# A change to a kernel

A Trainium2 kernel in raw Bass. Each change is traced through the code before it is run; then its result is given, and at the end why.

## The inputs

From the reference program:

~~~python
kernel_name = 'mk_recurrent_d1_jaxref_r4_cfdb0b'
_drawn_inputs = setup_inputs
def setup_inputs(seed: int=0):
    np.random.seed(seed)
    _w = jnp.asarray
    def _L0_attn_setup():
        import jax, jax.numpy as jnp
        import numpy as np
        B, T, D, H = (4, 512, 256, 16)
        HD = D // H
        def l2_norm(x, eps=1e-12):
            return x / jnp.maximum(jnp.linalg.norm(x, axis=-1, keepdims=True), eps)
        key = jax.random.key(seed)
        ks = jax.random.split(key, 11)
        std = 0.02
        w = lambda k, shape: jax.random.normal(k, shape, jnp.float32) * std
        return dict(x=jax.random.normal(ks[0], (B, T, D), jnp.float32), Wq=w(ks[1], (D, D)), Wk=w(ks[2], (D, D)), Wv=w(ks[3], (D, D)), Wgamma=w(ks[4], (D, H)), Wf1=w(ks[5], (D, HD)), Wf2=w(ks[6], (HD, D)), Wog1=w(ks[7], (D, HD)), Wog2=w(ks[8], (HD, D)), norm_w=jnp.ones((D,), jnp.float32), Wo=w(ks[9], (D, D)))
    _L0_attn_in = _L0_attn_setup()
    def _L0_ffn_setup():
        import jax, jax.numpy as jnp
        import numpy as np
        B, S, D = (2, 512, 256)
        E, K, DFF = (8, 2, 4 * 256)
        EPS_GATE = 1e-08
        EPS_LN = 1e-05
        key = jax.random.key(seed)
        ks = jax.random.split(key, 4)
        scaled = lambda k, shape, fan: jax.random.normal(k, shape, jnp.float32) / np.sqrt(fan).astype(np.float32)
        return {'x': jax.random.normal(ks[0], (B, S, D), jnp.float32), 'Wg': scaled(ks[1], (D, E), D), 'bg': jnp.zeros((E,), jnp.float32), 'W1': scaled(ks[2], (E, D, DFF), D), 'b1': jnp.zeros((E, DFF), jnp.float32), 'W2': scaled(ks[3], (E, DFF, D), DFF), 'b2': jnp.zeros((E, D), jnp.float32), 'gamma': jnp.ones((D,), jnp.float32), 'beta': jnp.zeros((D,), jnp.float32)}
    _L0_ffn_in = _L0_ffn_setup()
    _d = {'L0_attn_x': _L0_attn_in['x'], 'L0_attn_Wq': _L0_attn_in['Wq'], 'L0_attn_Wk': _L0_attn_in['Wk'], 'L0_attn_Wv': _L0_attn_in['Wv'], 'L0_attn_Wgamma': _L0_attn_in['Wgamma'], 'L0_attn_Wf1': _L0_attn_in['Wf1'], 'L0_attn_Wf2': _L0_attn_in['Wf2'], 'L0_attn_Wog1': _L0_attn_in['Wog1'], 'L0_attn_Wog2': _L0_attn_in['Wog2'], 'L0_attn_norm_w': _L0_attn_in['norm_w'], 'L0_attn_Wo': _L0_attn_in['Wo'], 'L0_ffn_Wg': _L0_ffn_in['Wg'], 'L0_ffn_bg': _L0_ffn_in['bg'], 'L0_ffn_W1': _L0_ffn_in['W1'], 'L0_ffn_b1': _L0_ffn_in['b1'], 'L0_ffn_W2': _L0_ffn_in['W2'], 'L0_ffn_b2': _L0_ffn_in['b2'], 'L0_ffn_gamma': _L0_ffn_in['gamma'], 'L0_ffn_beta': _L0_ffn_in['beta']}
    _x0 = _d['L0_attn_x']
    _d['L0_attn_x'] = jax.random.normal(jax.random.fold_in(jax.random.key(seed), 1), (8, 512, 256), dtype=_x0.dtype)
    del _x0
    return _d
def setup_inputs(seed=0):
    import zlib
    import numpy as np
    out = dict(_drawn_inputs(seed))
    spreads = {'L0_attn_norm_w': (1.0, 0.2),
     'L0_ffn_bg': (0.0, 0.1),
     'L0_ffn_b1': (0.0, 0.365),
     'L0_ffn_b2': (0.0, 0.1),
     'L0_ffn_gamma': (1.0, 0.2),
     'L0_ffn_beta': (0.0, 0.404)}
    factors = {'L0_attn_Wgamma': 8.0,
     'L0_attn_Wf1': 8.0,
     'L0_attn_Wf2': 8.0,
     'L0_attn_Wog1': 8.0,
     'L0_attn_Wog2': 8.0}
    for name, (base, spread) in spreads.items():
        noise = np.random.default_rng([zlib.crc32(name.encode()), seed]).standard_normal(out[name].shape)
        drawn = base * np.exp(spread * noise) if base else spread * noise
        out[name] = jnp.asarray(drawn.astype(out[name].dtype))
    for name, factor in factors.items():
        out[name] = (out[name] * factor).astype(out[name].dtype)
    return out
~~~

## The kernel

This version passes the check below. Parts that the changes do not touch are left out, as marked.

~~~python
from contextlib import ExitStack
import concourse.bass as bass
from concourse import mybir
F32 = mybir.dt.float32
ALU = mybir.AluOpType
ACT = mybir.ActivationFunctionType
AX = mybir.AxisListType
P = 128
B, T, D = 8, 512, 256
H, HD = 16, 16
E, DFF = 8, 1024
KC = D // P
FC = DFF // P
NT = B * T // P
NTB = T // P
REC = 6 * HD
A_, F_, O_, K_, Q_, V_ = (HD * n for n in range(6))
MT = 256
MH = MT // P
NM = (2 * B * T - E) // MT + E
RING = 16
NP = RING // 2
NCH = T // RING
ROW = HD + 1
CHAIN = 9
EPS = 1e-5
ZR = 3
ZP = P
ZN = NM * MT // (ZP * ZR)
RS = 4
OB = 6
SL = 4
FR = 16
XW = D + 2
HEAD = 4
WOVEN = NCH - 4
LAG = 5
STATS = ((0, 4), (4, 8), (8, 16), (16, 24), (24, 32))
NORMS = tuple((q, q + 4) for q in range(0, NT - 4, 4)) + ((NT - 4, NT - 1), (NT - 1, NT))
GM = 4
YR = 3
SR = 4
RB = 3
GATED = 3
SHARED = 7
LAND0, LAND_STEP = 390.0, 15.9
PAIR_STEP = 3.83
def build(nc, x, wq, wk, wv, wgamma, wf1, wf2, wog1, wog2, norm_w, wo,
          wg, bg, w1, b1, w2, b2, gamma, beta, out):
    ctx = ExitStack()
    with ctx:
        def sb(name, shape):
            return ctx.enter_context(nc.sbuf_tensor(name, shape, F32))
        def ps(name, shape):
            return ctx.enter_context(nc.psum_tensor(name, shape, F32))
        def sem(name):
            return ctx.enter_context(nc.semaphore(name))
        rec_d = nc.dram_tensor("rec_d", [NCH, RING, B, H, REC], F32, kind="Internal").ap()
        xs_d = nc.dram_tensor("xs_d", [NM * MT, XW], F32, kind="Internal").ap()
        y_d = nc.dram_tensor("y_d", [2 * NT * P + ZP * ZR, D], F32, kind="Internal").ap()
        o_d = nc.dram_tensor("o_d", [NCH, RING, B, D], F32, kind="Internal").ap()
        x_acc = sb("x_acc", [P, NT, XW])
        ident = sb("ident", [P, P])
# ... lines 64 to 95 left out
        work = sb("work", [P, 32 * D])
# ... lines 97 to 119 left out
        etab = ctx.enter_context(nc.sbuf_tensor("etab", [P, NM], mybir.dt.int32))
        slot = sb("slot", [P, NT, 2])
        idx = ctx.enter_context(nc.sbuf_tensor("idx", [P, 2 * NT], mybir.dt.uint32))
        ids = ctx.enter_context(nc.sbuf_tensor("ids", [P, 2, MH], mybir.dt.uint32))
# ... lines 124 to 133 left out
        rbh = sb("rbh", [P, RB, RING, REC])
        state = sb("state", [P, SR, HD, HD])
        prod_a = sb("prod_a", [P, NP, 3, HD, ROW])
        prod_q = sb("prod_q", [P, SR, 2, HD, ROW])
# ... lines 138 to 140 left out
        pair = sb("pair", [P, 2, NP])
        obh = sb("obh", [P, OB, RING, HD])
        psA = [ps(f"psA{n}", [P, 512]) for n in range(2)]
        psB = [ps(f"psB{n}", [P, 512]) for n in range(2)]
        psF = [ps(f"psF{n}", [P, 512]) for n in range(2)]
        psT = [ps(f"psT{n}", [P, 512]) for n in range(2)]
        sums = [psF[0], psF[1]]
        home_a = psT[1][:, 0:NP * HD].rearrange("p (n k) -> p n k", n=NP)
        home_u = psB[1][:, 0:4 * HD].rearrange("p (r j v) -> p r j v", r=2, j=2)
        home_o = psB[1][:, 4 * HD:4 * HD + HD * HD].rearrange("p (v k) -> p v k", v=HD)
        oTs = xTs
        sel = gw[:, 0, :, :].rearrange("p t e -> p (t e)")
        b2_flat = b2_sb[:, :, :].rearrange("a e n -> a (e n)")
        f_on = work[:, 0:FR * D].rearrange("p (u d) -> p u d", u=FR)
        fx, f_sg = (work[:, (FR + n * SL) * D:(FR + (n + 1) * SL) * D].rearrange("p (u d) -> p u d", u=SL)
                    for n in range(2))
        s_x = [sem(f"s_x{n}") for n in range(len(STATS))]
# ... lines 158 to 188 left out
        s_recd = [sem(f"s_recd{n}") for n in range(RS)]
# ... lines 190 to 198 left out
        s_sc = sem("s_sc")
# ... lines 200 to 225 left out
        s_pp = sem("s_pp")
        s_prep = sem("s_prep")
        s_chain = sem("s_chain")
        s_dec = sem("s_dec")
        s_q = sem("s_q")
        s_pad = sem("s_pad")
        s_o = sem("s_o")
        s_og = sem("s_og")
        s_od = [sem(f"s_od{n}") for n in range(OB)]
        s_fl = [sem(f"s_fl{n}") for n in range(SL)]
        s_fb = sem("s_fb")
        s_fs = sem("s_fs")
        s_fv = sem("s_fv")
# ... lines 239 to 259 left out
        N_W, N_C = 10, 9
        block = ctx.enter_context(nc.Block())
        def per_tile(eng, step, s=2):
            for n in range(s):
                step(n, n, True, False)
            with eng.Fori(1, NT // s - 1) as turn:
                for u in range(s):
                    step(turn * s + u, u, False, False)
            for n in range(NT - s, NT):
                step(n, n % s, False, True)
        def prepared(c):
            return 8 * min(c + 1, SHARED + 1) + (c >= SHARED) + 3 * max(0, c - SHARED)
        def shared(g):
            return g // NP >= SHARED
        def gate_outputs(eng, c):
            eng.tensor_tensor(obh[:, c % OB, :, :], obh[:, c % OB, :, :], rbh[:, c % RB, :, O_:O_ + HD], ALU.mult)\
                .then_inc(s_og, 1)
        def over_v(row):
            return row.unsqueeze(1).broadcast_to([P, HD, HD])
        def decay_and_read(eng, g):
            n, u = g % NP, g // NP % RB
            wide = [P, 2, HD, HD]
            rows = rbh[:, u, 2 * n:2 * n + 2, :].rearrange("p j c -> p (j c)")[:, F_:2 * REC - F_ + 2 * A_]
            rows = rows.rearrange("p (j c) -> p j c", j=2)[:, :, 0:HD]
            eng.tensor_tensor(prod_a[:, n, 1:3, :, 0:HD], state[:, g % SR, :, :].unsqueeze(1).broadcast_to(wide),
                              rows.unsqueeze(2).broadcast_to(wide), ALU.mult).then_inc(s_dec, 1)
        def read_left(eng, g):
            n, u = (g - 1) % NP, (g - 1) // NP % RB
            eng.tensor_tensor(prod_q[:, g % SR, 0, :, 0:HD], state[:, g % SR, :, :],
                              over_v(rbh[:, u, 2 * n + 1, Q_:Q_ + HD]), ALU.mult).then_inc(s_q, 1)
        def read_found(eng, g):
            n, u = g % NP, g // NP % RB
            eng.tensor_tensor(prod_q[:, g % SR, 1, :, 0:HD], state[:, g % SR, :, :],
                              over_v(rbh[:, u, 2 * n, Q_:Q_ + HD]), ALU.mult).then_inc(s_q, 1)
        def read_both(eng, g):
            n, u = g % NP, g // NP % RB
            wide = [P, 2, HD, HD]
            eng.tensor_tensor(prod_q[:, g % SR, :, :, 0:HD], state[:, g % SR, :, :].unsqueeze(1).broadcast_to(wide),
                              rbh[:, u, 2 * n - 1:2 * n + 1, Q_:Q_ + HD].unsqueeze(2).broadcast_to(wide),
                              ALU.mult).then_inc(s_q, 2)
        @block.sync
        def _(sp):
            def load_x(g):
                for n in range(*STATS[g]):
                    sp.dma_start(x_acc[:, n, 0:D], x_v[n]).then_inc(s_x[g], 16)
# ... lines 305 to 326 left out
            def spill(n):
                u4 = n % RS
                sp.wait_ge(s_rec, n + 1)
                sp.wait_ge(s_f, n + 1)
                sp.wait_ge(s_v, n + 1)
                sp.dma_start(rec_w[n], rec[:, u4, :, :].rearrange("p h c -> p (h c)")).then_inc(s_recd[u4], 16)
            def load_chunk(c, u):
                sp.dma_start(rbh[:, u, :, :], rec_r[c]).then_inc(s_rb[u], 16)
            def store_chunk(c):
                sp.wait_ge(s_og, c + 1)
                sp.dma_start(o_w[c], obh[:, c % OB, :, :]).then_inc(s_od[c % OB], 16)
            def next_chunk(c):
                sp.wait_ge(s_og, c + 1)
                sp.wait_ge(s_recd[(c + RB) % RS], 16 * ((c + RB) // RS + 1))
                load_chunk(c + RB, c % RB)
# ... lines 342 to 358 left out
            def fetch(n):
                sp.wait_ge(s_od[n % OB], 16 * (n // OB + 1))
                if n >= FR:
                    sp.wait_ge(s_oT, n - FR + 1)
                if n >= SL:
                    sp.wait_ge(s_fb, n - SL + 1)
                sp.dma_start(f_on[:, n % FR, :], o_r[n]).then_inc(s_fl[n % SL], 16)
            def fetch_x(n):
                if n >= SL:
                    sp.wait_ge(s_out[n % SL], 16 * (n // SL))
                sp.dma_start(fx[:, n % SL, :], x_v[n]).then_inc(s_xl[n % SL], 16)
            def store(n):
                sp.wait_ge(s_res, n + 1)
                sp.dma_start(out_v[n], fx[:, n % SL, :]).then_inc(s_out[n % SL], 16)
# ... lines 373 to 396 left out
        def _(pool):
# ... lines 398 to 416 left out
            def scales(g):
                lo, hi = STATS[g]
                pool.wait_ge(s_var, g + 1)
                pool.tensor_tensor(rstd[:, lo:hi], var[:, lo:hi], neghalf[:, lo:hi], ALU.pow).then_inc(s_pr, 1)
                pool.wait_ge(s_pr, g + 1)
                pool.tensor_tensor(shift[:, lo:hi], nmean[:, lo:hi], rstd[:, lo:hi], ALU.mult).then_inc(s_rstd, hi - lo)
# ... lines 423 to 446 left out
            def scatter(n, c):
                pool.indirect_dma_start(xs_d, bass.IndirectOffsetOnAxis(idx[:, 2 * n + c:2 * n + c + 1], 0),
                                        x_acc[:, n, :], None).then_inc(s_sc, 16)
            for n in range(NT):
                scatter(n, 0)
            pool.wait_ge(s_sc, 16 * NT)
            pool.tensor_copy(x_acc[:, :, D], gs[:, 4, :]).then_inc(s_idx, 1)
            pool.tensor_scalar(x_acc[:, :, D + 1], x_acc[:, :, D + 1], float(NT * P), None, ALU.add).then_inc(s_idx, 1)
            pool.wait_ge(s_idx, 3)
            for n in range(NT):
                scatter(n, 1)
            pool.wait_ge(s_sc, 32 * NT)
            def number(t):
                v = t % 2
                pool.wait_ge(s_xg[v], 16 * (t // 2 + 1))
                if t >= 2:
                    pool.wait_ge(s_yd[v], 16 * MH * (t // 2))
                pool.tensor_copy(ids[:, v, :], xg[v][:, :, D + 1]).then_inc(s_ids, 1)
            def land(t, q):
                v = t % 2
                pool.wait_ge(s_ids, t + 1)
                if t >= 1:
                    pool.wait_ge(s_yd[1 - v], 16 * MH * ((t + 1) // 2))
                if t >= 2:
                    pool.wait_ge(s_yd[v], 16 * MH * (t // 2))
                pool.wait_ge(s_ys, t * MH + (q + 3))
                pool.indirect_dma_start(y_d, bass.IndirectOffsetOnAxis(ids[:, v, q:q + 1], 0),
                                        ysb[v][:, q, :], None).then_inc(s_yd[v], 16)
            def spreads(j):
                lo, hi = 2 * j, 2 * j + 2
# ... lines 477 to 480 left out
                pool.wait_ge(s_yp, 2 * j + 2)
                pool.wait_ge(s_ynm, j + 1)
                pool.tensor_tensor(ysh[:, lo:hi], ynm[:, lo:hi], yrs[:, lo:hi], ALU.mult).then_inc(s_yr, 1)
            def products(g):
                c, n = g // NP, g % NP
                pool.wait_ge(s_chain, g * CHAIN + 1)
                if n == 0 and c == SHARED:
                    pool.wait_ge(s_prep, prepared(c))
                if n == 0 and c > SHARED:
                    pool.wait_ge(s_pp, 3 * (c - SHARED))
                decay_and_read(pool, g)
                pool.wait_ge(s_o, 2 * (g - SR) + 1)
                if n == 0:
                    read_left(pool, g)
                    read_found(pool, g)
                else:
                    read_both(pool, g)
            def out_scales(q):
                lo, hi = NORMS[q]
                pool.wait_ge(s_fv, q + 1)
                pool.tensor_tensor(rstd[:, lo:hi], var[:, lo:hi], neghalf[:, lo:hi], ALU.pow).then_inc(s_fp, 1)
                pool.wait_ge(s_fp, q + 1)
                pool.tensor_tensor(shift[:, lo:hi], nmean[:, lo:hi], rstd[:, lo:hi], ALU.mult).then_inc(s_fr, hi - lo)
            def sum_up(n):
                pool.wait_ge(s_xl[n % SL], 16 * (n // SL + 1))
                pool.wait_ge(s_sgm, n + 1)
                pool.tensor_tensor(fx[:, n % SL, :], fx[:, n % SL, :], f_sg[:, n % SL, :], ALU.add).then_inc(s_res, 1)
            def prepare_part(c, part):
                u, done = c % RB, 3 * (c - SHARED - 1)
                rows = rbh[:, u, :, :].rearrange("p (n j) c -> p n (j c)", j=2)
                wide = [P, NP, 2, HD]
                def both(column):
                    return rows[:, :, column:column + HD].unsqueeze(2).broadcast_to(wide)
                qa = rows[:, :, Q_:2 * REC - Q_].rearrange("p n (s w) -> p n s w", s=2)[:, :, :, 0:HD]
                fk = rows[:, :, F_:2 * K_ - F_].rearrange("p n (s w) -> p n s w", s=2)[:, :, :, 0:HD]
                if part == 0:
                    pool.wait_ge(s_rb[u], c // RB * 16 + 16)
                    pool.tensor_tensor(cross.rearrange("p s n k -> p n s k"), qa, both(K_), ALU.mult).then_inc(s_pp, 1)
                if part == 1:
                    pool.wait_ge(s_pp, done + 1)
                    pool.tensor_tensor(qa, qa, both(F_), ALU.mult).then_inc(s_pp, 1)
                if part == 2:
                    pool.wait_ge(s_pp, done + 2)
                    pool.tensor_tensor(fk, fk, both(REC + F_), ALU.mult).then_inc(s_pp, 1)
            number(0)
            landed = 0
            for g in range(SHARED * NP, T // 2):
                products(g)
                ready = LAND0 + landed // MH * LAND_STEP
                if landed < NM * MH and (g - SHARED * NP) * PAIR_STEP + LAND0 >= ready or g >= WOVEN * NP - 1:
                    while landed < NM * MH:
                        t, q = divmod(landed, MH)
                        land(t, q)
                        if q == 0 and t + 1 < NM:
                            number(t + 1)
                        landed += 1
                        if g < WOVEN * NP - 1:
                            break
                if g % NP == GATED and g // NP > SHARED:
                    pool.wait_ge(s_o, g // NP * RING)
                    gate_outputs(pool, g // NP - 1)
                if 4 <= g % NP < 7 and g // NP + 1 < NCH:
                    prepare_part(g // NP + 1, g % NP - 4)
                s = g - WOVEN * NP
                if s >= 0:
                    for q, (lo, hi) in enumerate(NORMS):
                        if s == hi:
                            out_scales(q)
# ... lines 549 to 558 left out
            def normal(n):
                act.wait_ge(s_rstd, n + 1)
                act.activation(x_acc[:, n, 0:D], x_acc[:, n, 0:D], ACT.Identity, bias=shift[:, bass.ds(n, 1)],
                               scale=rstd[:, bass.ds(n, 1)]).then_inc(s_xn, 1)
            def turned(n, u, first):
                act.wait_ge(s_T, n + 1)
                if not first:
                    act.wait_ge(s_L, n - 1)
                    act.wait_ge(s_Bp, n - 1)
                act.activation(xTs[u][:, :, :], psT[u][:, 0:D].rearrange("p (c t) -> p c t", c=KC), ACT.Copy)\
                    .then_inc(s_xTs, 1)
            def heads(row):
                return row.rearrange("p (h c) -> p h c", h=H)
# ... lines 572 to 618 left out
            def expert_of(t):
                return act.value_load(etab[0:1, bass.ds(t, 1)], min_val=0, max_val=E - 1)
            def load_w1(e, v):
                act.dma_start(w1_sb[v][:, :, :], w1_v[e]).then_inc(s_w1d[v], 16)
            def load_w2(e, v):
                act.dma_start(w2_sb[v][:, :, :], w2_v[e]).then_inc(s_w2d[v], 16)
            def load_rows(t, v):
                act.dma_start(xg[v][:, :, :], xs_v[t]).then_inc(s_xg[v], 16)
            def turn_rows(t, v):
                act.wait_ge(s_xgT, t + 1)
                act.activation(xgT[:, :, :], psT[0][:, :].rearrange("p (c t) -> p c t", c=KC), ACT.Copy).then_inc(s_xgs, 1)
# ... lines 630 to 668 left out
            def load_y(g):
                for c in range(2):
                    act.dma_start(yab[:, g % YR, c, :, :], y_v[c, g]).then_inc(s_yl[g % YR], 16)
            def summed(n):
                return sums[n // 2 % 2][:, n % 2 * D:(n % 2 + 1) * D]
# ... lines 674 to 686 left out
            def normed(j):
                act.wait_ge(s_yr, j + 1)
                for n in range(2 * j, 2 * j + 2):
                    if j >= GM:
                        act.wait_ge(s_yT, j - GM + 1)
                    act.activation(yn[:, n % (2 * GM), :], summed(n), ACT.Identity, bias=ysh[:, n:n + 1],
                                   scale=yrs[:, n:n + 1]).then_inc(s_yn, 1)
            def silu_g(j):
                act.wait_ge(s_yT, j + 1)
                if j >= 2:
                    act.wait_ge(s_gB, j - 1)
                for c in range(KC):
                    act.activation(gT[:, j % 2, c, :], psT[0][:, c * 2 * P:(c + 1) * 2 * P], ACT.Silu,
                                   bias=gb[:, 1, c:c + 1], scale=gb[:, 0, c:c + 1]).then_inc(s_gT, 1)
            def turned_back(j):
                act.wait_ge(s_gB, j + 1)
                act.activation(x_acc[:, 2 * j:2 * j + 2, 0:D], psB[0][:, :].rearrange("p (n d) -> p n d", n=2), ACT.Copy)\
                    .then_inc(s_g2, 2)
            def out_normed(n):
                act.wait_ge(s_fr, n + 1)
                act.activation(f_on[:, n % FR, :], f_on[:, n % FR, :], ACT.Identity, bias=shift[:, n:n + 1],
                               scale=rstd[:, n:n + 1]).then_inc(s_on, 1)
            def out_turned(n):
                act.wait_ge(s_oT, n + 1)
                if n >= 2:
                    act.wait_ge(s_s, n - 1)
                act.activation(oTs[n % 2][:, :, :], psT[0][:, 0:D].rearrange("p (c t) -> p c t", c=KC), ACT.Copy)\
                    .then_inc(s_oTs, 1)
# ... lines 715 to 734 left out
        def _(pe):
            def turn(n, u, first):
                pe.wait_ge(s_xn, n + 1)
                if not first:
                    pe.wait_ge(s_t1, n - 1)
                for c in range(KC):
                    mm = pe.transpose(psT[u][:, c * P:(c + 1) * P], x_acc[:, n, c * P:(c + 1) * P], ident[:, :])
                mm.then_inc(s_T, 1)
# ... lines 743 to 780 left out
            def turn_rows(t, v, nth):
                pe.wait_ge(s_xg[v], nth * 16 + 16)
                for c in range(KC):
                    for q in range(MH):
                        mm = pe.transpose(psT[0][:, c * MT + q * P:c * MT + (q + 1) * P],
                                          xg[v][:, q, c * P:(c + 1) * P], ident[:, :])
                mm.then_inc(s_xgT, 1)
            def expert_tile(t, v, nth, last):
                pe.wait_ge(s_w1d[v], nth * 16 + 16)
                pe.wait_ge(s_w2d[v], nth * 16 + 16)
                pe.wait_ge(s_xgs, t + 1)
                for m in range(FC):
# ... lines 793 to 797 left out
                    if m % 2 == 1:
                        mm.then_inc(s_h, 1)
                if not last:
                    turn_rows(t + 1, 1 - v, nth + v)
                e = pe.value_load(etab[0:1, bass.ds(t, 1)], min_val=0, max_val=E - 1)
                for q in range(MH):
                    pe.wait_ge(s_ys, t * MH + (q + 1))
                    for m in range(FC):
                        if q == 0:
                            pe.wait_ge(s_hb, t * FC + (m + 5))
                        pe.matmul(psF[q][:, 0:D], hT[:, m, q * P:(q + 1) * P], w2_sb[v][:, m, :],
                                  start=(m == 0), stop=False)
                    pe.matmul(psF[q][:, 0:D], ones[0:1, :], b2_flat[:, bass.ds(e * D, D)], start=False, stop=True)\
                        .then_inc(s_y, 1)
            turn_rows(0, 0, 0)
            with pe.Fori(0, (NM - 1) // 2) as tp:
                for v in range(2):
                    expert_tile(tp * 2 + v, v, tp, False)
            expert_tile(NM - 1, 0, (NM - 1) // 2, True)
            def add_experts(j):
                g = j // 2
                pe.wait_ge(s_yl[g % YR], 32 * (g // YR + 1))
                if j >= 2:
                    pe.wait_ge(s_yn, 2 * (j - 1))
                for n in range(2 * j, 2 * j + 2):
                    for c in range(2):
                        mm = pe.matmul(sums[j % 2][:, n % 2 * D:(n % 2 + 1) * D], ident[:, :], yab[:, g % YR, c, n % GM, :],
                                       start=(c == 0), stop=(c == 1))
                mm.then_inc(s_yab, 1)
            def turn_y(j):
                pe.wait_ge(s_yn, 2 * j + 2)
# ... lines 829 to 832 left out
                for c in range(KC):
                    for n in range(2 * j, 2 * j + 2):
                        mm = pe.transpose(psT[0][:, (2 * c + n % 2) * P:(2 * c + n % 2 + 1) * P],
                                          yn[:, n % (2 * GM), c * P:(c + 1) * P], ident[:, :])
                mm.then_inc(s_yT, 1)
            def turn_back(j):
                pe.wait_ge(s_gT, KC * (j + 1))
# ... lines 840 to 872 left out
        def _(dve):
# ... lines 874 to 896 left out
            def heads(row):
                return row.rearrange("p (h c) -> p h c", h=H)
            def sides(row):
                return row.rearrange("p (s h c) -> p h s c", s=2, h=H)
            def silu(n):
                u, u4 = n % 2, n % RS
                dve.wait_ge(s_sg, n + 1)
                if n >= RS:
                    dve.wait_ge(s_recd[u4], (n // RS) * 16)
                dve.tensor_tensor(rec[:, u4, :, K_:K_ + 2 * HD].rearrange("p h (s c) -> p h s c", s=2), sides(psA[u][:, :]),
                                  sides(sg[:, u, :]), ALU.mult).then_inc(s_kq, 1)
# ... lines 908 to 915 left out
            def scale_k(n):
                u, u4 = n % 2, n % RS
                dve.wait_ge(s_ng, n + 1)
                dve.tensor_tensor(rec[:, u4, :, K_:K_ + HD], rec[:, u4, :, K_:K_ + HD],
                                  rinv[:, u, :].unsqueeze(2).broadcast_to([P, H, HD]), ALU.mult).then_inc(s_kn, 1)
            def scale_a(n):
                u, u4 = n % 2, n % RS
                dve.wait_ge(s_kn, n + 1)
                dve.wait_ge(s_fg, n + 1)
                dve.scalar_tensor_tensor(out=rec[:, u4, :, A_:A_ + HD], in0=rec[:, u4, :, K_:K_ + HD], scalar=-1.0,
                                         in1=heads(f2[:, u, :]), op0=ALU.mult, op1=ALU.mult).then_inc(s_rec, 1)
            def route():
                wide = [P, NT, E]
                def over_e(v):
                    return gs[:, v, :].unsqueeze(2).broadcast_to(wide)
                rank = down8[:, :].unsqueeze(1).broadcast_to(wide)
                done = [0]
                def link(ins):
                    ins.then_inc(s_dG, 1)
                    done[0] += 1
                    dve.wait_ge(s_dG, done[0])
                ex, pr, m1, rest_, m2 = (gw[:, i, :, :] for i in range(5))
                dve.wait_ge(s_lg, NT)
                dve.wait_ge(s_id, 9)
                link(dve.tensor_reduce(gs[:, 0, :], logits[:, :, :], AX.X, ALU.max))
                dve.tensor_tensor(ex, logits[:, :, :], over_e(0), ALU.subtract).then_inc(s_gt, 1)
                dve.wait_ge(s_exp, 1)
                link(dve.tensor_reduce(gs[:, 1, :], ex, AX.X, ALU.add))
                link(dve.reciprocal(gs[:, 1, :], gs[:, 1, :]))
                link(dve.tensor_tensor(pr, ex, over_e(1), ALU.mult))
                def largest(values, top, at, mask):
                    link(dve.tensor_reduce(gs[:, top, :], values, AX.X, ALU.max))
                    link(dve.tensor_tensor(mask, values, over_e(top), ALU.is_equal))
                    link(dve.tensor_tensor(mask, mask, rank, ALU.mult))
                    link(dve.tensor_reduce(gs[:, at, :], mask, AX.X, ALU.max))
                    link(dve.tensor_tensor(mask, rank, over_e(at), ALU.is_equal))
                largest(pr, 2, 3, m1)
                link(dve.scalar_tensor_tensor(out=rest_.rearrange("p t e -> p (t e)"), in0=m1.rearrange("p t e -> p (t e)"),
                                              scalar=-2.0, in1=pr.rearrange("p t e -> p (t e)"), op0=ALU.mult, op1=ALU.add))
                largest(rest_, 4, 5, m2)
                dve.tensor_tensor(sel.rearrange("p (t e) -> p t e", e=E), m1, m2, ALU.add).then_inc(s_sel, 1)
                link(dve.tensor_tensor(gs[:, 0, :], gs[:, 2, :], gs[:, 4, :], ALU.add))
                link(dve.tensor_scalar(gs[:, 0, :], gs[:, 0, :], 1e-8, None, ALU.add))
                link(dve.reciprocal(gs[:, 0, :], gs[:, 0, :]))
                link(dve.tensor_tensor(gs[:, 4, :], gs[:, 4, :], gs[:, 0, :], ALU.mult))
                dve.wait_ge(s_xn, NT)
                dve.tensor_tensor(x_acc[:, :, D], gs[:, 2, :], gs[:, 0, :], ALU.mult).then_inc(s_gate1, 1)
                dve.wait_ge(s_cnt, 2)
                link(dve.tensor_copy(tot[:, :, :], psT[1][:, 0:NT * E].rearrange("p (t e) -> p t e", e=E)))
                for e in range(E):
                    link(dve.tensor_tensor_scan(cum[:, :, e], ones[:, 0:NT], tot[:, :, e], 0.0, ALU.mult, ALU.add))
                link(dve.tensor_tensor(cmp16[:, :, :], cum[:, NT - 1, :].unsqueeze(2).broadcast_to([P, E, B * T // MT]),
                                       thr[:, :].unsqueeze(1).broadcast_to([P, E, B * T // MT]), ALU.is_gt))
                link(dve.tensor_reduce(nte[:, 0, :], cmp16[:, :, :], AX.X, ALU.add))
                link(dve.tensor_tensor_scan(nte[:, 1, :], ones[:, 0:E], nte[:, 0, :], 0.0, ALU.mult, ALU.add))
                link(dve.tensor_tensor(nte[:, 2, :], nte[:, 1, :], nte[:, 0, :], ALU.subtract))
                link(dve.tensor_scalar(nte[:, 2, :], nte[:, 2, :], float(MT), None, ALU.mult))
                link(dve.tensor_tensor(cum[:, :, :], cum[:, :, :], tot[:, :, :], ALU.subtract))
                link(dve.tensor_tensor(cum[:, :, :], cum[:, :, :], psT[0][:, 0:NT * E].rearrange("p (t e) -> p t e", e=E), ALU.add))
                link(dve.tensor_tensor(cum[:, :, :], cum[:, :, :], nte[:, 2, :].unsqueeze(1).broadcast_to(wide), ALU.add))
                for c, mask in enumerate((m1, m2)):
                    link(dve.tensor_tensor(mask, mask, cum[:, :, :], ALU.mult))
                    link(dve.tensor_reduce(slot[:, :, c], mask, AX.X, ALU.add))
                across = [P, NM, E - 1]
                link(dve.tensor_tensor(cmpt[:, :, :], tidx[:, :].unsqueeze(2).broadcast_to(across),
                                       nte[:, 1, 0:E - 1].unsqueeze(1).broadcast_to(across), ALU.is_ge))
                link(dve.tensor_reduce(etab_f[:, :], cmpt[:, :, :], AX.X, ALU.add))
                dve.tensor_copy(etab[:, :], etab_f[:, :]).then_inc(s_slot, 2)
            def out_stats(n):
                dve.wait_ge(s_fl[n % SL], 16 * (n // SL + 1))
                dve.bn_stats(stats[:, n, :], f_on[:, n % FR, :]).then_inc(s_fb, 1)
            def out_spread(q):
                lo, hi = NORMS[q]
                dve.wait_ge(s_fb, hi)
                spread(lo, hi, s_fs, 6 * q)
                dve.tensor_scalar(var[:, lo:hi], lt[:, 2, 0:hi - lo], 1.0 / D, EPS, ALU.mult, ALU.add).then_inc(s_fv, 1)
            def gated(n):
                dve.wait_ge(s_s, n + 1)
                dve.wait_ge(s_g2, n + 1)
                if n >= SL:
                    dve.wait_ge(s_res, n - SL + 1)
                dve.tensor_tensor(f_sg[:, n % SL, :], psA[n % 2][:, 0:D], x_acc[:, n, 0:D], ALU.mult).then_inc(s_sgm, 1)
            def prepare(c, u):
# ... lines 999 to 1001 left out
                first = prepared(c - 1)
                dve.tensor_tensor(cross[:, 1, :, :], a2, k1, ALU.mult).then_inc(s_prep, 1)
                dve.tensor_tensor(cross[:, 0, :, :], q1, k1, ALU.mult).then_inc(s_prep, 1)
                dve.tensor_copy(prod_a[:, :, 0:3:2, :, HD], tok[:, :, :, V_:V_ + HD]).then_inc(s_prep, 1)
                dve.wait_ge(s_prep, first + 2)
                dve.tensor_tensor(a2, a2, f1, ALU.mult).then_inc(s_prep, 1)
                dve.tensor_tensor(q1, q1, f1, ALU.mult).then_inc(s_prep, 1)
                dve.tensor_tensor(k1, k1, f2_, ALU.mult).then_inc(s_prep, 1)
                dve.tensor_reduce(pair[:, :, :], cross[:, :, :, :], AX.X, ALU.add).then_inc(s_prep, 1)
                dve.wait_ge(s_prep, first + 6)
                dve.tensor_tensor(f1, f1, f2_, ALU.mult).then_inc(s_prep, 1)
                if c >= SHARED:
                    dve.tensor_copy(home_a, a1).then_inc(s_prep, 1)
                dve.wait_ge(s_prep, prepared(c))
            def prepared_rows(c, u):
                dve.wait_ge(s_pp, 3 * (c - SHARED))
                dve.wait_ge(s_chain, c * NP * CHAIN)
                tok = rbh[:, u, :, :].rearrange("p (n j) c -> p n j c", j=2)
                dve.tensor_copy(prod_a[:, :, 0:3:2, :, HD], tok[:, :, :, V_:V_ + HD]).then_inc(s_prep, 1)
                dve.tensor_copy(home_a, tok[:, :, 0, A_:A_ + HD]).then_inc(s_prep, 1)
                dve.tensor_reduce(pair[:, :, :], cross[:, :, :, :], AX.X, ALU.add).then_inc(s_prep, 1)
                dve.wait_ge(s_prep, prepared(c))
            def over_k(row):
                return row.unsqueeze(2).broadcast_to([P, HD, HD])
            def sum_row(g, side):
                row = 2 * g - 1 + side
                c = row // RING
                dve.wait_ge(s_q, min(2 * g + 1, T))
                dve.wait_ge(s_chain, min(g + 1, T // 2) * CHAIN)
                if row % RING == 0 and c >= OB:
                    dve.wait_ge(s_od[c % OB], c // OB * 16)
                dve.tensor_reduce(obh[:, c % OB, row % RING, :], prod_q[:, g % SR, side, :, :], AX.X, ALU.add).then_inc(s_o, 1)
            def two_steps(g, tile=None):
                n, u, par = g % NP, g // NP % RB, g % 2
                old, new = state[:, g % SR, :, :], state[:, (g + 1) % SR, :, :]
                u1, u2 = ubuf[:, par, 0, :], ubuf[:, par, 1, :]
                decayed = prod_a[:, n, 1, :, 0:HD]
                done = g * CHAIN + 1
                if tile is not None and tile < NT:
                    silu(tile)
                dve.wait_ge(s_chain, done)
                dve.tensor_tensor(prod_a[:, n, 0:3:2, :, 0:HD], old.unsqueeze(1).broadcast_to([P, 2, HD, HD]),
                                  rbh[:, u, 2 * n:2 * n + 2, A_:A_ + HD].unsqueeze(2).broadcast_to([P, 2, HD, HD]),
                                  ALU.mult).then_inc(s_chain, 1)
                dve.tensor_tensor(decayed, old, over_v(rbh[:, u, 2 * n, F_:F_ + HD]), ALU.mult).then_inc(s_dec, 1)
                dve.wait_ge(s_chain, done + 1)
                dve.tensor_reduce(ubuf[:, par, :, :], prod_a[:, n, 0:3:2, :, :], AX.X, ALU.add).then_inc(s_chain, 1)
                if g > 0:
                    read_left(dve, g)
                if g > 2:
                    sum_row(g - 2, 0)
                dve.wait_ge(s_chain, done + 2)
                dve.scalar_tensor_tensor(out=u2, in0=u1, scalar=pair[:, 1, n:n + 1], in1=u2, op0=ALU.mult, op1=ALU.add)\
                    .then_inc(s_chain, 1)
                dve.tensor_tensor(outer[:, 0, :, :], over_v(rbh[:, u, 2 * n, K_:K_ + HD]), over_k(u1), ALU.mult).then_inc(s_chain, 1)
                dve.wait_ge(s_chain, done + 3)
                dve.tensor_tensor(outer[:, 1, :, :], over_v(rbh[:, u, 2 * n + 1, K_:K_ + HD]), over_k(u2), ALU.mult)\
                    .then_inc(s_chain, 1)
                if tile is not None:
                    scale_k(tile - 1)
                    if tile < NT:
                        square_sums(tile)
                dve.wait_ge(s_chain, done + 4)
                dve.wait_ge(s_dec, g + 1)
                dve.tensor_tensor(decayed, decayed, outer[:, 0, :, :], ALU.add).then_inc(s_chain, 1)
                read_found(dve, g)
                dve.tensor_scalar(prod_q[:, g % SR, 1, :, HD], u1, pair[:, 0, n:n + 1], None, ALU.mult).then_inc(s_chain, 1)
                if tile is not None:
                    scale_a(tile - 1)
                dve.wait_ge(s_chain, done + 6)
                dve.tensor_tensor(new, decayed, outer[:, 1, :, :], ALU.add).then_inc(s_chain, 2)
                if g > 1:
                    sum_row(g - 2, 1)
            def two_shared_steps(g, out_tile=None):
                n, u, par = g % NP, g // NP % RB, g % 2
                old, new = state[:, g % SR, :, :], state[:, (g + 1) % SR, :, :]
                u1, u2, raw = home_u[:, par, 0, :], home_u[:, par, 1, :], ubuf[:, par, 1, :]
                done = g * CHAIN + 1
                dve.wait_ge(s_chain, done)
                dve.tensor_tensor(prod_a[:, n, 0, :, 0:HD], old, over_v(home_a[:, n, :]), ALU.mult).then_inc(s_chain, 1)
                sum_row(g - 2, 0)
                dve.wait_ge(s_chain, done + 1)
                dve.tensor_reduce(u1, prod_a[:, n, 0, :, :], AX.X, ALU.add).then_inc(s_chain, 1)
                sum_row(g - 2, 1)
                dve.wait_ge(s_chain, done + 2)
                dve.tensor_tensor(home_o, over_v(rbh[:, u, 2 * n, K_:K_ + HD]), over_k(u1), ALU.mult).then_inc(s_chain, 1)
                dve.wait_ge(s_dec, g + 1)
                dve.tensor_reduce(raw, prod_a[:, n, 2, :, :], AX.X, ALU.add).then_inc(s_chain, 1)
                dve.tensor_scalar(prod_q[:, g % SR, 1, :, HD], u1, pair[:, 0, n:n + 1], None, ALU.mult).then_inc(s_chain, 1)
                dve.wait_ge(s_chain, done + 4)
                dve.scalar_tensor_tensor(out=u2, in0=u1, scalar=pair[:, 1, n:n + 1], in1=raw, op0=ALU.mult, op1=ALU.add)\
                    .then_inc(s_chain, 1)
                dve.wait_ge(s_chain, done + 3)
                dve.tensor_tensor(home_o, prod_a[:, n, 1, :, 0:HD], home_o, ALU.add).then_inc(s_chain, 1)
                dve.wait_ge(s_chain, done + 6)
                dve.tensor_tensor(outer[:, 1, :, :], over_v(rbh[:, u, 2 * n + 1, K_:K_ + HD]), over_k(u2), ALU.mult)\
                    .then_inc(s_chain, 1)
                if out_tile is not None and out_tile < NT - 1:
                    out_stats(out_tile)
                dve.wait_ge(s_chain, done + 8)
                dve.tensor_tensor(new, home_o, outer[:, 1, :, :], ALU.add).then_inc(s_chain, 1)
                if out_tile is not None and out_tile >= LAG:
                    gated(out_tile - LAG)
                for q, (lo, hi) in enumerate(NORMS):
                    if out_tile is not None and out_tile == hi - 1 and hi < NT:
                        out_spread(q)
            def chunk(c, u, slots=None, outs=None):
                dve.wait_ge(s_rb[u], c // RB * 16 + 16)
                if c == SHARED:
                    dve.wait_ge(s_v, NT)
                    dve.wait_ge(s_gam, NT)
                if c <= SHARED:
                    prepare(c, u)
                else:
                    prepared_rows(c, u)
                for n in range(NP):
                    if slots is not None and slots + n == NT + 1:
                        route()
                    if n == GATED and 0 < c <= SHARED:
                        dve.wait_ge(s_o, c * RING)
                        gate_outputs(dve, c - 1)
                    if shared(c * NP + n):
                        two_shared_steps(c * NP + n, outs + n if outs is not None else None)
                    else:
                        two_steps(c * NP + n, slots + n if slots is not None and slots + n <= NT else None)
            in_stats(0)
            in_stats(1)
            dve.wait_ge(s_w, 16 * N_W)
# ... lines 1130 to 1137 left out
            for r in range(SR):
                dve.memset(prod_q[:, r, 0, :, HD], 0.0).then_inc(s_pad, 1)
            dve.memset(state[:, 0, :, :], 0.0).then_inc(s_chain, 1)
            dve.wait_ge(s_pad, SR)
            for c in range(NCH):
                chunk(c, c % RB, HEAD + c * NP if c < 4 else None, (c - WOVEN) * NP if c >= WOVEN else None)
            dve.wait_ge(s_chain, T // 2 * CHAIN + 1)
            read_left(dve, T // 2)
            for g in (T // 2 - 2, T // 2 - 1):
                for side in range(2):
                    sum_row(g, side)
            sum_row(T // 2, 0)
            dve.wait_ge(s_o, NCH * RING)
            gate_outputs(dve, NCH - 1)
            for n in range((NCH - WOVEN) * NP - LAG, NT - 1):
                gated(n)
            out_stats(NT - 1)
            out_spread(len(NORMS) - 1)
            gated(NT - 1)
_INS = ['L0_attn_x', 'L0_attn_Wq', 'L0_attn_Wk', 'L0_attn_Wv', 'L0_attn_Wgamma', 'L0_attn_Wf1', 'L0_attn_Wf2',
        'L0_attn_Wog1', 'L0_attn_Wog2', 'L0_attn_norm_w', 'L0_attn_Wo', 'L0_ffn_Wg', 'L0_ffn_bg', 'L0_ffn_W1',
        'L0_ffn_b1', 'L0_ffn_W2', 'L0_ffn_b2', 'L0_ffn_gamma', 'L0_ffn_beta']
_OUTS = [((B, T, D), 'float32')]
def kernel(**inputs):
# ... lines 1162 to 1167 left out
    for name in _INS:
        a = _np.ascontiguousarray(inputs[name])
        arrays[f"in_{name}_dram"] = a
        args.append(nc.dram_tensor(f"in_{name}_dram", a.shape, _mybir.dt.from_np(a.dtype), kind="ExternalInput").ap())
    for i, (shape, dtype) in enumerate(_OUTS):
        dt = _mybir.dt.from_np(_np.dtype(dtype))
        args.append(nc.dram_tensor(f"out_{i}_dram", shape, dt, kind="ExternalOutput").ap())
# ... lines 1175 to 1179 left out
~~~

## The check

Each version is built for the chip and then run in the instruction-level simulator with its race detector on. The run must end, and the outputs must be finite and agree with the reference within bounds. A version can fail by a data race, a semaphore race, a deadlock, NaN or inf, wrong values, a read of memory that it has not written, or a refusal by the build. The simulator fills memory that was never written with NaN and refuses most reads of bytes that still belong to an earlier tile. The race detector takes semaphore waits and drains, with what follows from them, as order. Queue order serves between TensorE's matmuls and transposes, except in the row-tile case below; on another engine it does not order a compute instruction's write after an earlier compute instruction's read, whatever the distance. It also counts as data races, when nothing orders them, two engines on one PSUM bank and 32-partition quadrant, reads included; two matmuls from different row tiles of one tiling mode into one bank and quadrant; and two Pool instructions in which different Q7 cores both read or both write the same 16 partitions, the cores being counted from each operand's start partition. A wait on an engine's compute instruction covers its earlier compute instructions. Most reads of SBUF or PSUM bytes last written under another tensor's name are refused, padding included.

## Change 1, to the kernel above

~~~diff
--- before.py
+++ after.py
@@ -42,7 +42,11 @@
 SR = 4
 RB = 3
 GATED = 3
+LATER = 6
 SHARED = 7
+SWITCH = 53
+SUMS = 32, 48
+SUMMED = range(2 * SUMS[0], 2 * SUMS[1] - 1)
 LAND0, LAND_STEP = 390.0, 15.9
 PAIR_STEP = 3.83
 def build(nc, x, wq, wk, wv, wgamma, wf1, wf2, wog1, wog2, norm_w, wo,
@@ -146,8 +150,10 @@
         psT = [ps(f"psT{n}", [P, 512]) for n in range(2)]
         sums = [psF[0], psF[1]]
         home_a = psT[1][:, 0:NP * HD].rearrange("p (n k) -> p n k", n=NP)
+        q_sums = psF[0][:, :].rearrange("p (r v) -> p r v", v=HD)
         home_u = psB[1][:, 0:4 * HD].rearrange("p (r j v) -> p r j v", r=2, j=2)
         home_o = psB[1][:, 4 * HD:4 * HD + HD * HD].rearrange("p (v k) -> p v k", v=HD)
+        q_rows = work[:, 32 * D - RING * HD * ROW:32 * D].rearrange("p (r v k) -> p r v k", r=RING, v=HD)
         oTs = xTs
         sel = gw[:, 0, :, :].rearrange("p t e -> p (t e)")
         b2_flat = b2_sb[:, :, :].rearrange("a e n -> a (e n)")
@@ -229,6 +235,7 @@
         s_dec = sem("s_dec")
         s_q = sem("s_q")
         s_pad = sem("s_pad")
+        s_ro = sem("s_ro")
         s_o = sem("s_o")
         s_og = sem("s_og")
         s_od = [sem(f"s_od{n}") for n in range(OB)]
@@ -268,12 +275,25 @@
             for n in range(NT - s, NT):
                 step(n, n % s, False, True)
         def prepared(c):
-            return 8 * min(c + 1, SHARED + 1) + (c >= SHARED) + 3 * max(0, c - SHARED)
+            return 8 * min(c + 1, SHARED + 1) + (c >= SHARED - 1) + (c >= SHARED) + 3 * max(0, c - SHARED)
         def shared(g):
-            return g // NP >= SHARED
+            return g >= SWITCH
+        def read_rows(g):
+            if SUMS[0] <= g < SUMS[1]:
+                return q_rows[:, 2 * g % RING:2 * g % RING + 2, :, :]
+            return prod_q[:, g % SR, :, :, :]
+        def summed(row):
+            return row + 1 - max(0, min(row + 1 - SUMMED.start, len(SUMMED)))
         def gate_outputs(eng, c):
-            eng.tensor_tensor(obh[:, c % OB, :, :], obh[:, c % OB, :, :], rbh[:, c % RB, :, O_:O_ + HD], ALU.mult)\
-                .then_inc(s_og, 1)
+            given = max(0, min(RING, SUMMED.stop - c * RING)) if SUMMED.start <= c * RING else 0
+            if given > 0:
+                at = c * RING - 2 * SUMS[0] + 1
+                ins = eng.tensor_tensor(obh[:, c % OB, 0:given, :], q_sums[:, at:at + given, :],
+                                        rbh[:, c % RB, 0:given, O_:O_ + HD], ALU.mult)
+            if given < RING:
+                ins = eng.tensor_tensor(obh[:, c % OB, given:, :], obh[:, c % OB, given:, :],
+                                        rbh[:, c % RB, given:, O_:O_ + HD], ALU.mult)
+            ins.then_inc(s_og, 1)
         def over_v(row):
             return row.unsqueeze(1).broadcast_to([P, HD, HD])
         def decay_and_read(eng, g):
@@ -285,11 +305,11 @@
                               rows.unsqueeze(2).broadcast_to(wide), ALU.mult).then_inc(s_dec, 1)
         def read_left(eng, g):
             n, u = (g - 1) % NP, (g - 1) // NP % RB
-            eng.tensor_tensor(prod_q[:, g % SR, 0, :, 0:HD], state[:, g % SR, :, :],
+            eng.tensor_tensor(read_rows(g)[:, 0, :, 0:HD], state[:, g % SR, :, :],
                               over_v(rbh[:, u, 2 * n + 1, Q_:Q_ + HD]), ALU.mult).then_inc(s_q, 1)
         def read_found(eng, g):
             n, u = g % NP, g // NP % RB
-            eng.tensor_tensor(prod_q[:, g % SR, 1, :, 0:HD], state[:, g % SR, :, :],
+            eng.tensor_tensor(read_rows(g)[:, 1, :, 0:HD], state[:, g % SR, :, :],
                               over_v(rbh[:, u, 2 * n, Q_:Q_ + HD]), ALU.mult).then_inc(s_q, 1)
         def read_both(eng, g):
             n, u = g % NP, g // NP % RB
@@ -455,7 +475,6 @@
             pool.wait_ge(s_idx, 3)
             for n in range(NT):
                 scatter(n, 1)
-            pool.wait_ge(s_sc, 32 * NT)
             def number(t):
                 v = t % 2
                 pool.wait_ge(s_xg[v], 16 * (t // 2 + 1))
@@ -484,12 +503,14 @@
             def products(g):
                 c, n = g // NP, g % NP
                 pool.wait_ge(s_chain, g * CHAIN + 1)
+                if g == SWITCH:
+                    pool.wait_ge(s_prep, prepared(c))
                 if n == 0 and c == SHARED:
                     pool.wait_ge(s_prep, prepared(c))
                 if n == 0 and c > SHARED:
                     pool.wait_ge(s_pp, 3 * (c - SHARED))
                 decay_and_read(pool, g)
-                pool.wait_ge(s_o, 2 * (g - SR) + 1)
+                pool.wait_ge(s_o, summed(2 * (g - SR)))
                 if n == 0:
                     read_left(pool, g)
                     read_found(pool, g)
@@ -522,12 +543,13 @@
                 if part == 2:
                     pool.wait_ge(s_pp, done + 2)
                     pool.tensor_tensor(fk, fk, both(REC + F_), ALU.mult).then_inc(s_pp, 1)
-            number(0)
             landed = 0
-            for g in range(SHARED * NP, T // 2):
+            for g in range(SWITCH, T // 2):
                 products(g)
+                if g == SHARED * NP:
+                    number(0)
                 ready = LAND0 + landed // MH * LAND_STEP
-                if landed < NM * MH and (g - SHARED * NP) * PAIR_STEP + LAND0 >= ready or g >= WOVEN * NP - 1:
+                if landed < NM * MH and g > SHARED * NP and (g - SHARED * NP) * PAIR_STEP + LAND0 >= ready or g >= WOVEN * NP - 1:
                     while landed < NM * MH:
                         t, q = divmod(landed, MH)
                         land(t, q)
@@ -537,9 +559,9 @@
                         if g < WOVEN * NP - 1:
                             break
                 if g % NP == GATED and g // NP > SHARED:
-                    pool.wait_ge(s_o, g // NP * RING)
+                    pool.wait_ge(s_o, summed(g // NP * RING - 1))
                     gate_outputs(pool, g // NP - 1)
-                if 4 <= g % NP < 7 and g // NP + 1 < NCH:
+                if 4 <= g % NP < 7 and SHARED < g // NP + 1 < NCH:
                     prepare_part(g // NP + 1, g % NP - 4)
                 s = g - WOVEN * NP
                 if s >= 0:
@@ -809,6 +831,18 @@
                                   start=(m == 0), stop=False)
                     pe.matmul(psF[q][:, 0:D], ones[0:1, :], b2_flat[:, bass.ds(e * D, D)], start=False, stop=True)\
                         .then_inc(s_y, 1)
+            for m in range(SUMS[0] // 4, SUMS[1] // 4):
+                at = (4 * m - SUMS[0]) * 2
+                pe.wait_ge(s_chain, (4 * m + 4) * CHAIN + 1)
+                pe.wait_ge(s_q, 2 * (4 * m + 3) + 1)
+                for c in range(SHARED - 1):
+                    if SUMS[0] < (c + 1) * NP and (c + 1) * NP + LATER < 4 * m + 4 and SUMMED.stop > c * RING:
+                        pe.wait_ge(s_og, c + 1)
+                for k in range(ROW):
+                    mm = pe.matmul(q_sums[:, at:at + NP, :], ident[:, :], q_rows[:, 8 * m % RING:8 * m % RING + NP, :, k],
+                                   start=(k == 0), stop=(k == ROW - 1))
+                mm.then_inc(s_ro, 1)
+            pe.wait_ge(s_og, (SUMMED.stop - 1) // RING + 1)
             turn_rows(0, 0, 0)
             with pe.Fori(0, (NM - 1) // 2) as tp:
                 for v in range(2):
@@ -1010,7 +1044,7 @@
                 dve.tensor_reduce(pair[:, :, :], cross[:, :, :, :], AX.X, ALU.add).then_inc(s_prep, 1)
                 dve.wait_ge(s_prep, first + 6)
                 dve.tensor_tensor(f1, f1, f2_, ALU.mult).then_inc(s_prep, 1)
-                if c >= SHARED:
+                if c >= SHARED - 1:
                     dve.tensor_copy(home_a, a1).then_inc(s_prep, 1)
                 dve.wait_ge(s_prep, prepared(c))
             def prepared_rows(c, u):
@@ -1025,12 +1059,14 @@
                 return row.unsqueeze(2).broadcast_to([P, HD, HD])
             def sum_row(g, side):
                 row = 2 * g - 1 + side
+                if row in SUMMED:
+                    return
                 c = row // RING
                 dve.wait_ge(s_q, min(2 * g + 1, T))
                 dve.wait_ge(s_chain, min(g + 1, T // 2) * CHAIN)
                 if row % RING == 0 and c >= OB:
                     dve.wait_ge(s_od[c % OB], c // OB * 16)
-                dve.tensor_reduce(obh[:, c % OB, row % RING, :], prod_q[:, g % SR, side, :, :], AX.X, ALU.add).then_inc(s_o, 1)
+                dve.tensor_reduce(obh[:, c % OB, row % RING, :], read_rows(g)[:, side, :, :], AX.X, ALU.add).then_inc(s_o, 1)
             def two_steps(g, tile=None):
                 n, u, par = g % NP, g // NP % RB, g % 2
                 old, new = state[:, g % SR, :, :], state[:, (g + 1) % SR, :, :]
@@ -1044,6 +1080,8 @@
                                   rbh[:, u, 2 * n:2 * n + 2, A_:A_ + HD].unsqueeze(2).broadcast_to([P, 2, HD, HD]),
                                   ALU.mult).then_inc(s_chain, 1)
                 dve.tensor_tensor(decayed, old, over_v(rbh[:, u, 2 * n, F_:F_ + HD]), ALU.mult).then_inc(s_dec, 1)
+                if SUMS[0] + NP <= g < SUMS[1] and g % 4 == 0:
+                    dve.wait_ge(s_ro, (g - NP - SUMS[0]) // 4 + 1)
                 dve.wait_ge(s_chain, done + 1)
                 dve.tensor_reduce(ubuf[:, par, :, :], prod_a[:, n, 0:3:2, :, :], AX.X, ALU.add).then_inc(s_chain, 1)
                 if g > 0:
@@ -1064,12 +1102,15 @@
                 dve.wait_ge(s_chain, done + 4)
                 dve.wait_ge(s_dec, g + 1)
                 dve.tensor_tensor(decayed, decayed, outer[:, 0, :, :], ALU.add).then_inc(s_chain, 1)
-                read_found(dve, g)
-                dve.tensor_scalar(prod_q[:, g % SR, 1, :, HD], u1, pair[:, 0, n:n + 1], None, ALU.mult).then_inc(s_chain, 1)
+                if g - 2 not in range(*SUMS):
+                    read_found(dve, g)
+                dve.tensor_scalar(read_rows(g)[:, 1, :, HD], u1, pair[:, 0, n:n + 1], None, ALU.mult).then_inc(s_chain, 1)
                 if tile is not None:
                     scale_a(tile - 1)
                 dve.wait_ge(s_chain, done + 6)
                 dve.tensor_tensor(new, decayed, outer[:, 1, :, :], ALU.add).then_inc(s_chain, 2)
+                if g - 2 in range(*SUMS):
+                    read_found(dve, g)
                 if g > 1:
                     sum_row(g - 2, 1)
             def two_shared_steps(g, out_tile=None):
@@ -1107,7 +1148,7 @@
                         out_spread(q)
             def chunk(c, u, slots=None, outs=None):
                 dve.wait_ge(s_rb[u], c // RB * 16 + 16)
-                if c == SHARED:
+                if c == SHARED - 1:
                     dve.wait_ge(s_v, NT)
                     dve.wait_ge(s_gam, NT)
                 if c <= SHARED:
@@ -1117,9 +1158,16 @@
                 for n in range(NP):
                     if slots is not None and slots + n == NT + 1:
                         route()
-                    if n == GATED and 0 < c <= SHARED:
-                        dve.wait_ge(s_o, c * RING)
+                    if 0 < c <= SHARED and n == (LATER if (c - 1) * RING in SUMMED else GATED):
+                        dve.wait_ge(s_o, summed(c * RING - 1))
+                        if (c - 1) * RING in SUMMED:
+                            dve.wait_ge(s_ro, (min(c * RING, SUMMED.stop) - SUMMED.start) // 8 + (c * RING < SUMMED.stop))
                         gate_outputs(dve, c - 1)
+                    if c * NP + n == SUMS[0]:
+                        for r in range(RS):
+                            dve.wait_ge(s_recd[r], 16 * (NT // RS))
+                        dve.memset(q_rows[:, 0::2, :, HD], 0.0).then_inc(s_pad, 1)
+                        dve.wait_ge(s_pad, SR + 1)
                     if shared(c * NP + n):
                         two_shared_steps(c * NP + n, outs + n if outs is not None else None)
                     else:
~~~

### Trace

1. Hunks in order.
   - Constants `LATER = 6`, `SWITCH = 53`, `SUMS = 32, 48`, `SUMMED = range(64, 95)`.
   - New views `q_sums` (whole bank psF[0], 32 rows of 16) and `q_rows` (`work` columns 3840 to 8191).
   - New semaphore `s_ro`.
   - `prepared`, `shared`, `read_rows`, `summed` and `gate_outputs` are altered or added.
   - `read_left` and `read_found` write through `read_rows`.
   - Pool: the final `s_sc` wait goes, products start at g=53, `number(0)` moves to g=56, and the waits on `s_o` use `summed`.
   - PE: a new loop for m=8..11, then a wait on `s_og`.
   - DVE: `home_a` from chunk 6, `sum_row` skips SUMMED rows, new `s_ro` waits, a moved `read_found`, a later gating, and a pad memset at g=32.

2. Do the `s_prep` counts agree? `prepared(5)`=48. Chunk 6 makes eight increments plus the `home_a` copy, so 57, and `prepared(6)`=56+1=57. Chunk 7 makes nine: 66 = 64+1+1. Chunk 8 adds three: 69. All agree. At g=53 Pool waits for 57, which covers the rbh rows and the pads.

3. Are the earlier psT[1] and psB[1] uses sound? `route()` runs where 4+8c+n=33, so g=29, and it reads psT[1] before `home_a` at g=48. The `s_v` and `s_gam` waits moved to c=6 along with it. The projection lines are partly left out, so nothing is held against the change here.

4. Layout of `q_rows`. g=32 uses slots 0 and 1, g=39 uses 14 and 15, and g=40 returns to slot 0. Sixteen rows of 272 fill 4352 columns, ending at 8192. PE m=8 reads slots 0..7 and m=9 reads 8..15. Side-0 pads are set by `dve.memset(q_rows[:, 0::2, :, HD], 0.0)`, and side-1 pads by the tensor_scalar counted on `s_chain`. PE waits for `(4m+4)*CHAIN+1` and for `s_q` 2(4m+3)+1. For m=8 these are 325 and 71. After pair g, `s_q` is 2g+1, so both products are covered.

5. Reuse of the slots: g=40 waits for `s_ro` 1 and g=44 for 2, both before `read_left`. Slots 0..7 belong to m=8 and 8..15 to m=9, so those waits suffice.

6. The skipped `sum_row` also drops its `s_q` waits. Could `new` at g overwrite state[g-3] under an unfinished `read_found(g-3)`? That read now follows `new(g-3)`, and at g-2 the wait for `done + 1` covers an instruction issued later on DVE. The state write is ordered.

7. PE into psF[0]. `at` is 0, 8, 16, 24 for m=8..11, each with eight rows. Index i holds row 63+i. `start=(k == 0)` clears bits over the bank, but, as the Trainium skill's PSUM page states, not data. Earlier groups are already finished, so they keep their sums. The fp32 views and the identity operand are legal.

8. Gating of chunk 4, at c=5, n=6 (g=46). `s_o` needs summed(79)=80-16=64, which is rows 0..63. `s_ro` needs (80-64)//8+1=3. Rows 64..79 are indices 1..16, made by m=8, 9, 10. Three is exact. PE m=11 waits for `s_og` 5, because 40+6<48, so PE writes nothing in the bank during this read.

9. Gating of chunk 5, at c=6, n=6 (g=54). `given` = min(16, 95-80) = 15 and `at` = 17, so DVE reads indices 17..31. Those come from m=10 (16..23) and m=11 (24..31), so four increments are needed. The wait is `(min(c * RING, SUMMED.stop) - SUMMED.start) // 8 + (c * RING < SUMMED.stop)` = (95-64)//8 + (96<95) = 3+0 = 3. The fourth group is not waited for.

10. Does another path order m=11 before that read?
    - The DVE waits on `s_ro` in `two_steps` ask for 1 and 2 only.
    - After m=11 PE meets `pe.wait_ge(s_og, 6)`, whose sixth increment is this gating itself, so no later PE work can carry the order.
    - Pool's `s_dec` at g=53 rests on `s_chain` and `s_prep`; neither follows m=11.
    - The sync engine's chunk loads wait for `s_og` and `s_recd`.

    PE may start m=11 once the chain reaches 433, near g=48, and usually ends before g=54, but only time separates them. The write of indices 24..31 and DVE's read in the same bank and quadrants are unordered. The PSUM page asks for a semaphore guard by bank and quadrant; this one is short by one.

11. Pool counts from g=53: summed(98)=99-31=68, against 64 early rows plus rows 95..98, so `prod_q` slot reuse is right. At chunk 6, summed(95)=65; at chunk 7, summed(111)=81. Both match. The removed `s_sc` wait leaves the ordering to the readers of `xs_d`, whose lines are left out.

12. The tail still holds `dve.wait_ge(s_o, NCH * RING)`, that is 512. `sum_row` would visit rows 0..511, 512 in all, but `if row in SUMMED: return` drops 31, and `s_o` ends at 481. PE counts on `s_ro`, not `s_o`. No printed line supplies the missing 31, so DVE would stop there for ever, at the very end of the recurrence.

13. Weighing. Two faults stand. The one in step 12 hangs the run on every schedule, after chunk 31. The one in step 9 is an absent ordering between PE and DVE on psF[0], met at g=54 on every schedule by a detector that takes only waits and drains, with what follows from them, as order between engines, long before the tail. The forecast is a data race on psF[0] first, with the hang behind it should the run get that far.

Verdict before the run: it fails with a data race (chance of passing: 2 in 100).

### Result

The version failed with a data race.

~~~text
PsumBankConflict: PSUM bank conflict (core 0): DVE READ(psF0) and the earlier PE WRITE(psF0) both use PSUM bank 4, partitions 0-31, and nothing orders them: the earlier instruction is PE instruction #359 and engine DVE is only synchronized with PE instructions through #342.
Prior Instruction I-5372 :  PE Matmult out=[dt.float32@psF0_set+384:[[512, 128], [1, 128]]] in=[dt.float32@work_set+6032:[[8192, 128], [17, 128]], dt.float32@ident_set:[[128, 128], [1, 128]]] start_tensor_calc=False stop_tensor_calc=True tile_size=(128, 128) tile_position=(0, 0)  update:S[s_ro]++1
Current Instruction I-8129 : DVE TensorTensor wait:S[s_ro]>=3 out=[dt.float32@obh_set+1280:[[1536, 128], [1, 240]]] in=[dt.float32@psF0_set+272:[[512, 128], [1, 240]], dt.float32@rbh_set+3104:[[4608, 128], [96, 15], [1, 16]]] op=AluOpType.mult 
~~~

## Trying a fix

Steps 9 and 10 found it: the read at psF0+272 (index 17, 240 values) waits for `s_ro` 3, while the write at +384 (index 24) is m=11's. The last index 31 needs 31//8+1=4. The repair also mends step 12's tail: 481, not 512.

~~~diff
--- before.py
+++ after.py
@@ -1162,5 +1162,5 @@
                         dve.wait_ge(s_o, summed(c * RING - 1))
                         if (c - 1) * RING in SUMMED:
-                            dve.wait_ge(s_ro, (min(c * RING, SUMMED.stop) - SUMMED.start) // 8 + (c * RING < SUMMED.stop))
+                            dve.wait_ge(s_ro, (min(c * RING, SUMMED.stop) - SUMMED.start) // 8 + 1)
                         gate_outputs(dve, c - 1)
                     if c * NP + n == SUMS[0]:
@@ -1196,5 +1196,5 @@
                     sum_row(g, side)
             sum_row(T // 2, 0)
-            dve.wait_ge(s_o, NCH * RING)
+            dve.wait_ge(s_o, summed(T - 1))
             gate_outputs(dve, NCH - 1)
             for n in range((NCH - WOVEN) * NP - LAG, NT - 1):
~~~

Chunk 4 still waits for 3 and chunk 5 now for 4. PE's m=11 needs only chain 433, `s_q` 95 and `s_og` 5, all reached before g=54, so no cycle forms. The tail waits for summed(511)=481, exactly the increments made. The remaining risk is later reuse of `work` or `x_acc` in left-out lines, where the removed `s_sc` wait might matter; a pass is likelier. Chance of passing: 84 in 100.

The patched version passed the check.

The patched version passed. The run confirms that the race and the stop at the tail are both gone, though the two hunks were not tested apart. It was not run on a chip. The patch cures both faults: the wait of 4 adds only the order that reading group m=11 needs, chunk 4 still waits for 3, and no part of the change is given up. The forecast's remark on `work` and `x_acc` reuse rested on left-out lines.

## Why change 1 failed

The deciding rule, from the check, is that two engines on one PSUM bank and quadrant need an order; the Trainium skill's PSUM page asks for the same guard. Before the change DVE summed these rows itself into `obh`, and the wait on `s_o` covered them.

For the tail, a wait for at least a count can end only if that many increments are made.

A chip has no order for the race either. By the PSUM page an overlap raises `PSUM_COLLISION` and returns wrong data, and an early read takes unfinished sums. How often the timing would allow it was not run.

The trace in hindsight. The forecast of a data race was right. Step 9 decided it by setting the required 4 against the computed 3, and step 10 ruled out other paths. Both hold.

Step 12's second fault is real in the code. The failing run stopped before it, and the patched version does not have it.

Step 3 on the projections and step 11 on the readers of `xs_d` rested on left-out lines. The repair touches neither, and the passing run settles both for the simulator only.

To carry over. When sums move to another engine that signals once per group, compute for each reader the group holding its last index, above all where the range ends off a group boundary. When rows leave a counted semaphore, recount every wait on it, the final one included.
